# A change to a kernel

A Trainium2 kernel in raw Bass. Each change is traced through the code before it is run; then its result is given, and at the end why.

## The kernel

This version passes the check below. Parts that the changes do not touch are left out, as marked.

~~~python
from contextlib import ExitStack
import concourse.bass as bass
from concourse import mybir
F32 = mybir.dt.float32
F32R = mybir.dt.float32r
BF16 = mybir.dt.bfloat16
I32 = mybir.dt.int32
U32 = mybir.dt.uint32
ALU = mybir.AluOpType
ACT = mybir.ActivationFunctionType
AX = mybir.AxisListType
P = 128
B, S, D = 8, 512, 256
KD = D // P
TB = S // P
HEADS, DH = 16, 16
STRIP = 64
HC = HEADS * STRIP // P
PART = 32
# ... lines 20 to 23 left out
NE = 8
H = 512
KH = H // P
NT = B * TB
ROW = D + NE
AHEAD = 4
HIT_GROUP = NT // 4
TILES = (2 * B * S + NE * (P - 1)) // P
TW = TILES + TILES % 2
ROUTE_REST = 3240
BIG = 1.0e30
W1_AT, W2_AT, W3_AT = 0, KD * H, KD * H + KH * H
# ... lines 36 to 42 stand in the diff
UNITS = TB * HEADS
PAIR = 2
T_LAG, PV_LAG = 1, 2
INV_LAG, RT_LAG, NORM_LAG = 1, 2, 3
STEPS = UNITS // PAIR + NORM_LAG
def units_at(step):
    def units(n):
        return range(PAIR * n, PAIR * n + PAIR) if 0 <= PAIR * n < UNITS else ()
# ... lines 51 to 58 stand in the diff
           [(None, 0)] + [(("x1", t2), 0) for t2 in range(TB // 2)] +
           [(("h", t), piece) for t in range(TB) for piece in range(H_PIECES)] +
           [(("next", o), k) for o in range(KD) for k in range(KD)] +
           [(("ht", k), 0) for k in range(KD)] + [(("gate", 0), 0), (("softmax", 0), 0)])
def filler_at(step, feeds, leads):
    name, piece = FILLERS[step]
# ... lines 65 to 67 left out
def opening(attends, feeds):
# ... lines 69 to 80 left out
def psum_plan(attends, feeds, leads):
# ... lines 82 to 95 left out
    for step in range(STEPS):
        ss, ts, pvs, _, rt, _ = units_at(step) if attends else ((), (), (), None, None, None)
# ... lines 98 to 103 left out
        name, piece = filler_at(step, feeds, leads)
        if name is not None and piece == 0 and name[0] != "softmax":
            take(name, "filler")
        for pv in pvs:
# ... lines 108 to 111 left out
class Round:
    first_plan, first_uses = psum_plan(True, False, True)
    full_plan, full_uses = psum_plan(True, True, True)
    end_plan, end_uses = psum_plan(True, True, False)
    last_plan, last_uses = psum_plan(False, True, False)
    def __init__(self, b):
        first, end, last = (isinstance(b, int) and b == i for i in (0, B - 1, B))
        self.n = b
        self.b = None if last else b
        self.p = None if first else b - 1
        self.leads = not end and not last
        self.plan = (Round.first_plan if first else Round.end_plan if end else Round.last_plan if last
                     else Round.full_plan)
        self.opening = opening(not last, not first)
    def filler(self, step):
        return filler_at(step, self.p is not None, self.leads)
    def start(self, i, more=0):
        if isinstance(self.n, int) and self.n == 0:
            return more
        if isinstance(self.n, int) and self.n == B:
            return Round.total(i) - Round.last_uses[i] + more
        return self.n * Round.full_uses[i] + (Round.first_uses[i] - Round.full_uses[i] + more)
    @staticmethod
    def total(i):
        return Round.first_uses[i] + (B - 2) * Round.full_uses[i] + Round.end_uses[i] + Round.last_uses[i]
def build_kernel(nc, xT, x_cond_w, x_cond_b, itok, wq, wk, wv, wo, wi_t, wo_t, lora_c, lora_e,
# ... lines 138 to 140 left out
    wsplit = nc.dram_tensor("wsplit", [NE, P, 2, W_ALL], F32, kind="Internal").ap()
# ... lines 142 to 144 left out
    with outer:
        def sb(name, shape, dt, ctx=outer):
            return ctx.enter_context(nc.sbuf_tensor(name, shape, dt))
        def sem(name):
            return outer.enter_context(nc.semaphore(name))
        bank = [outer.enter_context(nc.psum_tensor(f"bank{i}", [P, 512], F32)) for i in range(8)]
# ... lines 151 to 177 stand in the diff
        wq_raw = sb("wq_raw", [P, KD, D], F32, part_a)
        wk_sb = sb("wk_sb", [P, KD, D], F32, part_a)
        wv_sb = sb("wv_sb", [P, KD, D], F32, part_a)
        wo_sb = sb("wo_sb", [P, KD, D], F32, part_a)
        sel_sb = sb("sel_sb", [P, 4, 4, P], F32R, part_a)
        nmax = sb("nmax", [P, 8], F32, part_a)
        rsum = sb("rsum", [P, 2, HEADS], F32, part_a)
# ... lines 185 to 197 left out
        with ExitStack() as shared:
            parts = sb("parts", [P, KD, 4, S], F32R, shared)
        hid_high = sb("hid_high", [P, KF, S], F32R, part_a)
# ... lines 201 to 206 stand in the diff
            x1t = sb("x1t", [P, KD, S], F32, shared)
        ht_sb = sb("ht_sb", [P, KD, S], F32, part_a)
# ... lines 209 to 212 left out
        gsum = sb("gsum", [P, TB], F32, part_a)
        ginv = sb("ginv", [P, TB], F32, part_a)
# ... lines 215 to 221 stand in the diff
        run_e = sb("run_e", [1, NE], I32)
        run_end = sb("run_end", [1, NE], I32)
        gather_id = sb("gather_id", [P, TILES], U32)
        scatter_id = sb("scatter_id", [P, TILES], U32)
        with ExitStack() as route:
# ... lines 227 to 231 left out
            hot = [sb(f"hot{c}", [P, NT, NE], F32, route) for c in range(2)]
            hots = sb("hots", [P, NT, NE], BF16, route)
# ... lines 234 to 239 stand in the diff
            s_j = sb("s_j", [P, 2, NT], F32, route)
            s_i = sb("s_i", [P, 2, NT], I32, route)
            hit_r = sb("hit_r", [P, 2, HIT_GROUP, P], F32R, route)
            hit_j = sb("hit_j", [P, 2, HIT_GROUP, TW], F32, route)
            hit_v = sb("hit_v", [P, 2, HIT_GROUP, TW], F32R, route)
            ids_f = sb("ids_f", [P, TILES], F32, route)
# ... lines 246 to 261 stand in the diff
        gid = sb("gid", [P, 1], U32)
        sid = sb("sid", [P, 1], U32)
# ... lines 264 to 278 left out
        full = [sem(f"bank{i}_filled") for i in range(8)]
        free = [sem(f"bank{i}_drained") for i in range(8)]
# ... lines 281 to 301 left out
        s_vzero = sem("s_vzero")
# ... lines 303 to 307 left out
        s_rconst = sem("s_rconst")
# ... lines 309 to 315 left out
        s_wpiece = sem("s_wpiece")
        s_whigh = sem("s_whigh")
# ... lines 318 to 323 stand in the diff
        s_xg = sem("s_xg")
        s_wsel = sem("s_wsel")
# ... lines 326 to 334 left out
        s_tick = sem("s_tick")
        s_add = sem("s_add")
        N_CONST, N_MID, N_RC = 5, 7, 5
        BX, BT1, BT2, BL1, BL2, BL3 = 0, 1, 2, 3, 4, 5
# ... lines 339 to 342 left out
        def drained(eng, name, rd):
            i, k = rd.plan[name]
            eng.wait_ge(free[i], rd.start(i, k + 2))
        def vacant(eng, name, rd, after=()):
            least = {rd.plan[name][0]: rd.plan[name][1] + 1}
            for other in after:
                i, k = rd.plan[other]
                least[i] = max(least.get(i, 0), k + 2)
            for i, v in least.items():
                eng.wait_ge(free[i], rd.start(i, v))
        def at(name, rd):
            return bank[rd.plan[name][0]]
        def done(ins, name, rd):
            ins.then_inc(full[rd.plan[name][0]], 1)
        def taken(ins, name, rd):
            ins.then_inc(free[rd.plan[name][0]], 1)
# ... lines 359 to 369 left out
        def _(sp):
# ... lines 371 to 448 left out
            sp.dma_start(mask_f[:, :], maskd).then_inc(s_const, 16)
            sp.dma_start(sel_f[:, :, :, :], sel).then_inc(s_sel_f, 16)
            sp.dma_start(wo_sb[:, :, :], wo).then_inc(s_mid, 16)
# ... lines 452 to 458 left out
            sp.dma_start(gb_sb[:, :], gate_b.partition_broadcast(P)).then_inc(s_mid, 16)
            turn(Round(0))
# ... lines 461 to 480 stand in the diff
            sp.wait_ge(s_wsplit, 32 * NE * W_PIECES)
# ... lines 482 to 487 stand in the diff
                    sp.wait_ge(full[BL3], v_out)
                    sp.sem_inc(s_tick, 1)
                if r >= 1:
                    sp.wait_ge(s_w, 16 * r)
                sp.dma_start(wst[:, (r + 1) % W_SLOTS, :, :].bitcast(F32),
                             wsplit[bass.ds(e_run, 1), :, :, :].rearrange("o p h n -> (o p) h n")).then_inc(s_w, 16)
            sp.wait_ge(s_w, 16 * NE)
            sp.wait_ge(s_add, 16 * TILES)
        @block.tensor
        def _(pe):
            for i in range(8):
                pe.sem_inc(free[i], 1)
            def mm(*a, **k):
                return nc.tensor.matmul(*a, **k)
            def product(rd, n, piece=None):
# ... lines 503 to 561 left out
                elif what == "hid":
# ... lines 563 to 567 left out
                    for k in range(KD) if piece is None else (piece,):
                        cols = slice(m * P, (m + 1) * P)
# ... lines 570 to 606 left out
            def turn(rd):
# ... lines 608 to 617 left out
                for step in range(STEPS):
                    n_fill, piece = rd.filler(step)
# ... lines 620 to 623 left out
                    ss, ts, pvs, _, rt, _ = units_at(step)
# ... lines 625 to 644 left out
                    if rt is not None:
                        n = ("rt", rt)
                        pe.wait_ge(s_rrep, b * TB + (rt + 1))
                        vacant(pe, n, rd)
                        for k in range(KD):
                            ins = nc.tensor.transpose(at(n, rd)[:, k * P:(k + 1) * P],
                                                      rrep[:, k * P:(k + 1) * P], id_f[:, :])
# ... lines 652 to 671 stand in the diff
            with pe.Fori(1, B - 1) as b:
                turn(Round(b))
# ... lines 674 to 676 left out
            pe.wait_ge(s_rconst, 16 * N_RC)
            pe.wait_ge(free[PRE_BANK], before_b[PRE_BANK] + 1)
# ... lines 679 to 685 left out
            ins.then_inc(full[PRE_BANK], 1)
            pe.wait_ge(free[ID_BANK], before_b[ID_BANK] + 1)
            for n in range(2 * NT // HIT_GROUP):
                pe.wait_ge(s_hit_r, n + 1)
                pe.wait_ge(s_hit_v, n + 1)
                for t in range(HIT_GROUP):
                    ins = mm(bank[ID_BANK][:, 0:TW], hit_r[:, n % 2, t, :], hit_v[:, n % 2, t, :],
# ... lines 693 to 705 stand in the diff
                pe.wait_ge(s_xg, 16 * j + 16)
                pe.wait_ge(free[BX], up(BX, j))
                for k in range(KD):
                    ins = nc.tensor.transpose(bank[BX][:, k * P:(k + 1) * P], xg[:, k * P:(k + 1) * P], id_f[:, :])
                ins.then_inc(full[BX], 1)
            def g_trans(j, g, s_g, bt):
                pe.wait_ge(s_g, j + 1)
                pe.wait_ge(free[bt], up(bt, j))
                for k in range(KH):
                    ins = nc.tensor.transpose(bank[bt][:, k * P:(k + 1) * P], g[:, k * P:(k + 1) * P], id_f[:, :])
                ins.then_inc(full[bt], 1)
            def dense(dst, high, low, where, first, width, ks):
                for k in range(ks):
                    cols = slice(first + k * width, first + (k + 1) * width)
                    w_h, w_l = (wst[:, bass.ds(where, 1), part, cols].rearrange("p o n -> p (o n)") for part in (0, 1))
                    mm(dst, high[:, k, :], w_h, start=(k == 0), stop=False)
# ... lines 722 to 732 stand in the diff
                dense(bank[BL2][:, :], g1t_high, g1t_low, where, W2_AT, H, KH).then_inc(full[BL2], 1)
            def layer3(j, where):
                pe.wait_ge(free[BT2], up(BT2, j) + 1)
# ... lines 736 to 766 stand in the diff
                if what == "cond" or what == "next" and piece == KD - 1:
                    if m == 0:
# ... lines 769 to 771 left out
                elif what in ("q", "k"):
                    filled(act, n, rd)
                    nc.scalar.copy(parts[:, m, 0 if what == "q" else 2, :], at(n, rd)[:, :]).then_inc(s_hi, 1)
# ... lines 775 to 783 stand in the diff
                elif what == "x1t":
                    drained(act, n, rd)
                    nc.scalar.copy(x_high[:, m, :], x1t[:, m, :]).then_inc(s_x_high, 1)
                    return
                elif what in ("fold_i", "fold_o"):
# ... lines 789 to 793 left out
                    nc.scalar.copy(dst, at(n, rd)[:, :]).then_inc(s_eff_high, 1)
                    return
                elif what == "hid" and piece in (None, KD - 1):
                    filled(act, n, rd)
                    nc.scalar.activation(hid_high[:, m, :], at(n, rd)[:, :], ACT.Relu).then_inc(s_hid_high, 1)
# ... lines 799 to 814 left out
            def turn(rd):
                b, p = rd.b, rd.p
                for n in rd.opening:
                    if p is None and n == ("q", 0):
                        act.wait_ge(s_const, 16 * N_CONST)
                        nc.scalar.copy(id_b[:, :], id_f[:, :])
                        nc.scalar.copy(mask_b[:, :], mask_f[:, :]).then_inc(s_idb, 1)
                        act.wait_ge(s_vzero, 1)
                    if p is None and n == ("qs", 0):
# ... lines 824 to 829 stand in the diff
                        if n_fill is not None:
                            take(rd, n_fill, piece)
                        continue
                    ss, ts, _, _, rt, _ = units_at(step)
                    for s in ss:
                        i, h = divmod(s, HEADS)
                        n = ("s", s)
                        act.wait_ge(s_max, b * UNITS + (s + 1))
# ... lines 838 to 854 stand in the diff
                        if rt > 0:
                            drained(act, ("pv", rt - 1), rd)
# ... lines 857 to 869 left out
            def high(j, i, dst, n, s_high):
                act.wait_ge(full[i], fl(i, j))
                nc.scalar.copy(dst[:, :, :].rearrange("p k t -> p (k t)"), bank[i][:, 0:n]).then_inc(s_high, 1)
            def step(p, has):
# ... lines 874 to 892 left out
        def _(dve):
# ... lines 894 to 898 left out
            def low_part(rd, n):
# ... lines 900 to 905 left out
                elif what in ("fold_i", "fold_o"):
                    dve.wait_ge(s_eff_high, p * FOLDS + (fold_index(n) + 1))
                    if what == "fold_i":
                        cols = slice(m % 2 * 512, (m % 2 + 1) * 512)
# ... lines 910 to 914 left out
            def take(rd, n, piece=None):
                what, m = n
                b, p = rd.b, rd.p
                if what in ("q", "k"):
# ... lines 919 to 921 left out
                    ins = V.scalar_tensor_tensor(parts[:, m, slot + 1, :], parts[:, m, slot, :].bitcast(F32), -1.0,
# ... lines 923 to 935 left out
                elif what == "x1t":
# ... lines 937 to 939 left out
                    ins = V.tensor_tensor(x1t[:, m, :], at(n, rd)[:, :], x_res[:, m, :], ALU.add)
                elif what == "hid" and piece in (None, KD - 1):
                    dve.wait_ge(s_hid_high, p * KF + (m + 1))
                    ins = V.scalar_tensor_tensor(hid_low[:, m, :], at(n, rd)[:, :], 0.0,
# ... lines 944 to 975 left out
            def turn(rd):
# ... lines 977 to 982 left out
                for step in range(STEPS):
                    n_fill, piece = rd.filler(step - 1) if step > 0 else (None, 0)
# ... lines 985 to 994 left out
                    if norm is not None:
                        n = ("pv", norm)
                        drained(dve, ("rt", norm), rd)
# ... lines 998 to 1001 left out
                    for t in ts:
                        if not on_act(t):
# ... lines 1004 to 1010 stand in the diff
                        drained(dve, ("s", inv * HEADS + HEADS - 1), rd)
                        V.reciprocal(rinv[:, :], rsum[:, inv % 2, :]).then_inc(s_chain, 1)
                        dve.wait_ge(s_chain, b * TB + (inv + 1))
                        V.tensor_copy(rrep[:, :].rearrange("p (h d) -> p h d", d=DH),
                                      rinv[:, :].unsqueeze(2).to_broadcast([P, HEADS, DH])).then_inc(s_rrep, 1)
# ... lines 1016 to 1024 left out
            def link(ins):
                links[0] += 1
                ins.then_inc(s_rchain, 1)
                dve.wait_ge(s_rchain, links[0])
            def over_e(ap):
                return ap.unsqueeze(2).to_broadcast([P, NT, NE])
            for i in range(8):
                dve.wait_ge(full[i], before_b[i])
                dve.wait_ge(free[i], before_b[i] + 1)
            dve.wait_ge(s_rconst, 16 * N_RC)
            link(V.memset(ones_b[:, :], 1.0))
# ... lines 1036 to 1042 stand in the diff
                link(V.tensor_tensor(rk[:, :, :], src[:, :, :], over_e(m1[:, :]), ALU.is_equal))
                link(V.tensor_tensor(rk[:, :, :], rk[:, :, :],
                                     thr_sb[:, 2 * NT:2 * NT + NE].unsqueeze(1).to_broadcast([P, NT, NE]), ALU.mult))
# ... lines 1046 to 1051 left out
            V.tensor_tensor(hots[:, :, :], hot[0][:, :, :], hot[1][:, :, :], ALU.add).then_inc(s_ohot, 1)
            dve.wait_ge(full[PRE_BANK], before_b[PRE_BANK] + 1)
            link(V.tensor_tensor(cmpt[:, :, :],
# ... lines 1055 to 1062 stand in the diff
            dve.wait_ge(free[PRE_BANK], before_b[PRE_BANK] + 2)
            for c in range(2):
                link(V.tensor_tensor(rk[:, :, :], hot[c][:, :, :], pre[:, :, :], ALU.mult))
                link(V.tensor_reduce(slot[:, :], rk[:, :, :], AX.X, ALU.add))
                link(V.tensor_copy(s_i[:, 0, :], slot[:, :]))
# ... lines 1068 to 1073 stand in the diff
                    dve.wait_ge(s_hitu, n - 1)
                V.tensor_tensor(hit_r[:, n % 2, :, :], iota_r_sb[:, :].unsqueeze(1).to_broadcast([P, HIT_GROUP, P]),
                                s_r[:, c, t0:t0 + HIT_GROUP].unsqueeze(2).to_broadcast([P, HIT_GROUP, P]),
                                ALU.is_equal).then_inc(s_hit_r, 1)
                if n >= 2:
                    dve.wait_ge(s_hit_v, n - 1)
# ... lines 1080 to 1117 stand in the diff
            for d in range(AHEAD):
                link(V.tensor_copy(etab[:, 0:TILES - d, d], expert_f[:, d:TILES]))
            dve.wait_ge(s_hitu, 2 * NT // HIT_GROUP)
            V.tensor_copy(ids_g[:, :], bank[ID_BANK][:, 0:TILES]).then_inc(free[ID_BANK], 1)
            dve.wait_ge(free[ID_BANK], before_b[ID_BANK] + 2)
# ... lines 1123 to 1135 left out
            def up(i, j):
                return before_c[i] + 1 + j
# ... lines 1138 to 1152 left out
            def step(p, has):
# ... lines 1154 to 1160 left out
                if has(p - 2):
                    dve.wait_ge(full[BL3], fl(BL3, p - 2))
                    V.tensor_tensor(y0[:, :], bank[BL3][:, 0:D], b3_sb[:, bass.ds(e[0], 1), :].rearrange("p o n -> p (o n)"),
                                    ALU.add).then_inc(free[BL3], 1)
                if has(p):
                    low(p, BT1, g1t_low, g1t_high, H, s_g1h)
                if has(p - 2):
                    dve.wait_ge(free[BL3], up(BL3, p - 2) + 1)
                    if not (isinstance(p, int) and p == 2):
                        dve.wait_ge(s_add, 16 * (p - 2))
                    V.tensor_scalar(y_sb[:, :], y0[:, :], wsel[:, bass.ds(p - 2, 1)], None, ALU.mult).then_inc(s_y, 1)
# ... lines 1172 to 1178 left out
            with dve.Fori(3, TILES - 1) as p:
                step(p, lambda j: True)
            for p in range(TILES - 1, TILES + 2):
# ... lines 1182 to 1209 stand in the diff
                pool.wait_ge(s_hit_j, n + 1)
                if n >= 2:
                    pool.wait_ge(s_hitu, n - 1)
                nc.gpsimd.tensor_tensor(hit_v[:, n % 2, :, :], hit_j[:, n % 2, :, :],
                                        tok_sb[:, t0:t0 + HIT_GROUP].unsqueeze(2).to_broadcast([P, HIT_GROUP, TW]),
                                        ALU.mult).then_inc(s_hit_v, 1)
            pool.wait_ge(s_route, 1)
            pool.wait_ge(s_hout, 16 * B + 1)
            pool.wait_ge(s_x1out, 16 * B + 1)
            def gather(j, vj1):
                nc.gpsimd.tensor_copy(gid[:, :], gather_id[:, bass.ds(j, 1)]).then_inc(s_gid, 1)
                pool.wait_ge(s_gid, vj1)
                pool.sem_inc(s_tick, 1)
                nc.gpsimd.indirect_dma_start(
                    xg[:, :], None, hrows, bass.IndirectOffsetOnAxis(ap=gid[:, 0:1], axis=0),
                    bounds_check=B * S - 1, oob_is_err=False).then_inc(s_xg, 16)
# ... lines 1226 to 1256 left out
def kernel(**inputs):
# ... lines 1258 to 1261 left out
    def chunked(w):
        n, k, m = w.shape
        return w.reshape(n, k // P, P, m).transpose(0, 2, 1, 3)
    def get(name):
        return _np.asarray(inputs[name])
# ... lines 1267 to 1269 left out
    data = {
        "xT": chunked(get("x").transpose(0, 2, 1)),
        "cond_w": chunked(get("L0_cond_weight").transpose(0, 2, 1)),
        "cond_b": get("L0_cond_bias").reshape(NE, KD, P).transpose(0, 2, 1),
        "itok": get("itok_B_0_7").reshape(1, B),
# ... lines 1275 to 1281 stand in the diff
        "lora_e": lora_rows(*(get("L0_cond2_experts_" + n) for n in ("wi_a", "wi_b", "wo_a", "wo_b"))),
        "gate_w": chunked(get("L0_ffn_gate_w")[None])[0],
# ... lines 1284 to 1295 left out
        "iota_r": _np.tile(iota, (P, 1)),
        "iota_t": _np.tile(_np.arange(TW, dtype=_np.float32), (P, 1)),
        "tok": (_np.arange(NT)[None, :] * P + _np.arange(P)[:, None] + 1).astype(_np.float32),
        "thr": _np.tile(_np.concatenate([_np.arange(2 * NT) * P, NE - _np.arange(NE), _np.tri(NE).reshape(-1),
# ... lines 1300 to 1313 left out
~~~

## The check

Each version is built for the chip and then run in the instruction-level simulator with its race detector on. The run must end, and the outputs must be finite and agree with the reference within bounds. A version can fail by a data race, a semaphore race, a deadlock, NaN or inf, wrong values, a read of memory that it has not written, or a refusal by the build. The simulator fills memory that was never written with NaN and refuses most reads of bytes that still belong to an earlier tile.

## Change 1, to the kernel above

~~~diff
--- before.py
+++ after.py
@@ -36,7 +36,8 @@
 W_ALL = W3_AT + KH * D
 W_PIECE = 512
 W_PIECES = W_ALL // W_PIECE
-W_STEP = 4
+W_OPENING = (0, 10)
+W_STEPS = (2, 8, 14, 19, 23, 28)
 W_SLOTS = 3
 RUN_AT = 2 * NT + NE
 PV_BANK = 6
@@ -51,8 +52,14 @@
     def tile(n):
         per = HEADS // PAIR
         return n // per if 0 <= n < UNITS // PAIR and n % per == per - 1 else None
-    return (units(step), units(step - T_LAG), units(step - PV_LAG),
+    def quad(n):
+        return range(PAIR * (n - 1), PAIR * (n + 1)) if n % 2 and 0 < PAIR * n < UNITS else ()
+    return (units(step), units(step - T_LAG), quad(step - PV_LAG),
             tile(step - INV_LAG), tile(step - RT_LAG), tile(step - NORM_LAG))
+PT_SLOTS = 6
+def place_of(h):
+    k, a, c = h // 8, h // 4 % 2, h % 4
+    return 8 * k + 2 * c + a
 HID_EARLY = 4
 H_PIECES = 4
 FILLERS = ([(("hid", j), k) for j in range(HID_EARLY, KF) for k in range(KD)] +
@@ -151,27 +158,22 @@
         id_f = sb("id_f", [P, P], F32)
         id_b = sb("id_b", [P, P], BF16)
         mask_b = sb("mask_b", [P, P], BF16)
-        mask_f = sb("mask_f", [P, P], F32)
         itok_sb = sb("itok_sb", [1, B], I32)
         gb_sb = sb("gb_sb", [P, NE], F32)
         logits = sb("logits", [P, NT, NE], F32)
-        tri_f = sb("tri_f", [P, P], F32)
-        iota_r_sb = sb("iota_r_sb", [P, P], F32)
-        iota_t_sb = sb("iota_t_sb", [P, TW], F32)
-        tok_sb = sb("tok_sb", [P, NT], F32)
-        thr_sb = sb("thr_sb", [P, RUN_AT + NE * NE + NE + 1], F32)
         attn = ExitStack()
         with attn:
             q_sb = sb("q_sb", [P, HC, S], F32R, attn)
             k_sb = sb("k_sb", [P, HC, S], F32R, attn)
-            v_sb = sb("v_sb", [P, TB, HEADS // 2, 2, 2, DH], F32, attn)
+            v_sb = sb("v_sb", [P, TB, HEADS, 2, DH], F32, attn)
             probs = sb("probs", [P, 4, S], F32, attn)
-            probs_t = sb("probs_t", [P, 4, S], F32, attn)
+            probs_t = sb("probs_t", [P, PT_SLOTS, S], F32, attn)
             x_in = sb("x_in", [P, KD, S], F32, attn)
             cond = sb("cond", [P, KD, S], F32, attn)
         with ExitStack() as weights:
             wst = sb("wst", [P, W_SLOTS, 2, W_ALL], F32R, weights)
         attn_space = sb("attn_space", [P, 2, 2, W_ALL], F32)
+        behind_attn = sb("behind_attn", [P, PT_SLOTS - 4, S], F32)
         x_res = sb("x_res", [P, KD, S], F32, part_a)
         wc_sb = sb("wc_sb", [P, KD, D], F32, part_a)
         bc_sb = sb("bc_sb", [P, KD], F32, part_a)
@@ -201,6 +203,8 @@
         with ExitStack() as shared:
             sel_f = sb("sel_f", [P, 4, 4, P], F32, shared)
         hid_low = sb("hid_low", [P, KF, S], F32R, part_a)
+        with ExitStack() as shared:
+            mask_f = sb("mask_f", [P, P], F32, shared)
         x1_sb = sb("x1_sb", [P, TB, D], F32, part_a)
         h_sb = sb("h_sb", [P, TB, ROW], F32, part_a)
         with ExitStack() as shared:
@@ -215,7 +219,12 @@
         w_rest = sb("w_rest", [P, W_PIECE], F32, part_a)
         w_high = sb("w_high", [P, W_PIECE], F32R, part_a)
         part_a.close()
-        weight_space = sb("weight_space", [P, 2, W_ALL], F32)
+        weight_space = sb("weight_space", [P, 2 * W_ALL - (PT_SLOTS - 4) * S], F32)
+        tri_f = sb("tri_f", [P, P], F32)
+        iota_r_sb = sb("iota_r_sb", [P, P], F32)
+        iota_t_sb = sb("iota_t_sb", [P, TW], F32)
+        tok_sb = sb("tok_sb", [P, NT], F32)
+        thr_sb = sb("thr_sb", [P, RUN_AT + NE * NE + NE + 1], F32)
         etab = sb("etab", [1, TILES, AHEAD], I32)
         slots = sb("slots", [1, TILES, AHEAD], I32)
         nwait = sb("nwait", [1, TILES], I32)
@@ -234,6 +243,7 @@
             pre = sb("pre", [P, NT, NE], F32, route)
             cmpt = sb("cmpt", [P, NE, NT * 2], F32, route)
             ntile = sb("ntile", [P, NE], F32, route)
+            sums = sb("sums", [P, NE, NE], F32, route)
             tbase = sb("tbase", [P, NE + 1], F32, route)
             slot = sb("slot", [P, NT], F32, route)
             s_r = sb("s_r", [P, 2, NT], F32, route)
@@ -246,16 +256,18 @@
             ids_g = sb("ids_g", [P, TILES], F32, route)
             starts = sb("starts", [1, TILES, NE - 1], F32, route)
             expert_f = sb("expert_f", [1, TILES], F32, route)
-            tb9 = sb("tb9", [1, NE + 1], F32, route)
             used = sb("used", [1, NE], F32, route)
             nth = sb("nth", [1, NE], F32, route)
             sq = sb("sq", [1, NE, NE], F32, route)
             sq2 = sb("sq2", [1, NE, NE], F32, route)
             run_f = sb("run_f", [1, 2, NE], F32, route)
+            sq3 = sb("sq3", [1, NE, NE], F32, route)
+            sq4 = sb("sq4", [1, NE, NE], F32, route)
+            begun2 = sb("begun2", [1, TILES, NE], F32, route)
             begun = sb("begun", [1, TILES, NE], F32, route)
             nrun = sb("nrun", [1, TILES], F32, route)
             turns = sb("turns", [1, 2, TILES], F32, route)
-            place = sb("place", [1, TILES], F32, route)
+            place = sb("place", [1, 2, TILES], F32, route)
         xg = sb("xg", [P, ROW], F32)
         xgt_high = sb("xgt_high", [P, KD, P], F32R)
         xgt_low = sb("xgt_low", [P, KD, P], F32R)
@@ -318,6 +330,7 @@
         s_wlow = sem("s_wlow")
         s_wsplit = sem("s_wsplit")
         s_runs = sem("s_runs")
+        s_slots = sem("s_slots")
         s_w = sem("s_w")
         s_bias = sem("s_bias")
         s_gid = sem("s_gid")
@@ -461,20 +474,17 @@
             with sp.Fori(1, B - 1) as b:
                 turn(Round(b))
             turn(Round(B - 1), last=True)
-            sp.dma_start(tri_f[:, :], tri).then_inc(s_rconst, 16)
-            sp.dma_start(iota_r_sb[:, :], iota_r).then_inc(s_rconst, 16)
-            sp.dma_start(iota_t_sb[:, :], iota_t).then_inc(s_rconst, 16)
-            sp.dma_start(tok_sb[:, :], tok).then_inc(s_rconst, 16)
-            sp.dma_start(thr_sb[:, :], thr).then_inc(s_rconst, 16)
-            for i in range(8):
-                sp.wait_ge(full[i], Round(B).start(i))
-                sp.wait_ge(free[i], Round(B).start(i) + 1)
             turn(Round(B))
             sp.wait_ge(s_x1out, 16 * B + 1)
             sp.wait_ge(s_hout, 16 * B + 1)
             for i in range(8):
                 sp.wait_ge(full[i], before_b[i])
                 sp.wait_ge(free[i], before_b[i] + 1)
+            sp.dma_start(tri_f[:, :], tri).then_inc(s_rconst, 16)
+            sp.dma_start(iota_r_sb[:, :], iota_r).then_inc(s_rconst, 16)
+            sp.dma_start(iota_t_sb[:, :], iota_t).then_inc(s_rconst, 16)
+            sp.dma_start(tok_sb[:, :], tok).then_inc(s_rconst, 16)
+            sp.dma_start(thr_sb[:, :], thr).then_inc(s_rconst, 16)
             sp.dma_start(b1_sb[:, :, :].rearrange("p e d -> p (e d)"), b1.partition_broadcast(P)).then_inc(s_bias, 16)
             sp.dma_start(b2_sb[:, :, :].rearrange("p e d -> p (e d)"), b2.partition_broadcast(P)).then_inc(s_bias, 16)
             sp.dma_start(b3_sb[:, :, :].rearrange("p e d -> p (e d)"), b3.partition_broadcast(P)).then_inc(s_bias, 16)
@@ -482,6 +492,8 @@
             sp.wait_ge(s_runs, 1)
             for r in range(NE):
                 e_run = sp.value_load(run_e[0:1, r:r + 1], min_val=0, max_val=NE - 1)
+                if r == W_SLOTS:
+                    sp.wait_ge(s_runs, 2)
                 if r >= W_SLOTS:
                     v_end = sp.value_load(run_end[0:1, r - W_SLOTS:r - W_SLOTS + 1], min_val=0, max_val=TILES)
                     v_out = sp.snap(v_end + before_c[BL3])
@@ -652,20 +664,23 @@
                         done(ins, n, rd)
                     if n_fill is not None:
                         product(rd, n_fill, piece)
-                    for pv in pvs:
-                        i, h = divmod(pv, HEADS)
+                    if pvs:
+                        i, h0 = divmod(pvs[0], HEADS)
                         n = ("pv", i)
-                        if h == 0:
-                            vacant(pe, n, rd, [("t", pv)])
+                        if h0 == 0:
+                            vacant(pe, n, rd, [("t", pv) for pv in pvs])
                         else:
-                            drained(pe, ("t", pv), rd)
-                        r, col = PART * (h % 8 // 2), P * (h // 8)
+                            for pv in pvs[2:]:
+                                drained(pe, ("t", pv), rd)
+                        k, half = divmod(h0 // 4, 2)
                         for kb in range(i + 1):
-                            ins = mm(at(n, rd)[r:r + PART, col:col + P],
-                                     v_sb[:, kb, h // 2, h % 2, :, :].rearrange("p a d -> p (a d)"),
-                                     probs_t[:, pv % 4, kb * P:(kb + 1) * P],
-                                     start=(h % 2 == 0 and kb == 0), stop=(h % 2 == 1 and kb == i))
-                        if h == HEADS - 1:
+                            for pv in pvs:
+                                h, c = pv % HEADS, pv % 4
+                                ins = mm(at(n, rd)[PART * c:PART * (c + 1), k * P:(k + 1) * P],
+                                         v_sb[:, kb, h, :, :].rearrange("p a d -> p (a d)"),
+                                         probs_t[:, pv % PT_SLOTS, kb * P:(kb + 1) * P],
+                                         start=(half == 0 and kb == 0), stop=(half == 1 and kb == i))
+                        if h0 + 4 == HEADS:
                             done(ins, n, rd)
             turn(Round(0))
             pe.wait_ge(s_mid, 16 * N_MID)
@@ -693,13 +708,15 @@
                              start=(n == 0 and t == 0), stop=(n == 2 * NT // HIT_GROUP - 1 and t == HIT_GROUP - 1))
                 ins.then_inc(s_hitu, 1)
             pe.wait_ge(s_route, 1)
-            s_regs = [pe.alloc_register(f"pe_slot{d}") for d in range(3)]
-            def places(p):
-                j = p - 2
-                at_ = bass.ds(max(j, 0), 1) if isinstance(j, int) else bass.ds(j, 1)
-                pe.load(s_regs, slots[0:1, at_, 0:3].rearrange("p o d -> p (o d)"))
-                e = [pe.snap(reg, min_val=0, max_val=W_SLOTS - 1) for reg in s_regs]
-                return [None] * -j + e if isinstance(j, int) and j < 0 else e
+            pe.wait_ge(s_slots, 1)
+            s_regs = [pe.alloc_register(f"pe_slot{d}") for d in range(AHEAD)]
+            def places(j):
+                pe.load(s_regs, slots[0:1, bass.ds(j, 1), :].rearrange("p o d -> p (o d)"))
+                return [pe.snap(reg, min_val=0, max_val=W_SLOTS - 1) for reg in s_regs[:3]]
+            def place_of_tile(j):
+                return pe.value_load(slots[0:1, j, 0:1], min_val=0, max_val=W_SLOTS - 1)
+            def loads_until(j):
+                return pe.value_load(nwait[0:1, bass.ds(j, 1)], min_val=16, max_val=16 * NE)
             def up(i, j):
                 return before_c[i] + 1 + j
             def x_trans(j):
@@ -722,11 +739,10 @@
                     mm(dst, high[:, k, :], w_l, start=False, stop=False)
                     ins = mm(dst, low[:, k, :], w_h, start=False, stop=(k == ks - 1))
                 return ins
-            def layer1(p, where):
-                v_w = pe.value_load(nwait[0:1, bass.ds(p, 1)], min_val=16, max_val=16 * NE)
+            def layer1(j, where, v_w):
                 pe.wait_ge(s_w, v_w)
                 pe.sem_inc(s_tick, 1)
-                pe.wait_ge(free[BX], up(BX, p) + 1)
+                pe.wait_ge(free[BX], up(BX, j) + 1)
                 dense(bank[BL1][:, :], xgt_high, xgt_low, where, W1_AT, H, KD).then_inc(full[BL1], 1)
             def layer2(j, where):
                 pe.wait_ge(free[BT1], up(BT1, j) + 1)
@@ -736,31 +752,40 @@
                 pe.wait_ge(free[BL3], up(BL3, j))
                 dense(bank[BL3][:, 0:D], g2t_high, g2t_low, where, W3_AT, D, KH).then_inc(full[BL3], 1)
             def step(p, has):
-                where = places(p)
-                if has(p):
-                    layer1(p, where[2])
-                if has(p + 1):
-                    x_trans(p + 1)
-                if has(p - 1):
-                    layer2(p - 1, where[1])
+                if isinstance(p, int) and p < 2:
+                    at3, at2, at1 = None, place_of_tile(p), place_of_tile(p + 1)
+                else:
+                    at3, at2, at1 = places(p - 2)
+                v_w = loads_until(p + 1) if has(p + 1) else None
                 if has(p):
                     g_trans(p, g1, s_g1, BT1)
                 if has(p - 2):
-                    layer3(p - 2, where[0])
+                    layer3(p - 2, at3)
                 if has(p - 1):
                     g_trans(p - 1, g2, s_g2, BT2)
+                if has(p + 1):
+                    layer1(p + 1, at1, v_w)
+                if has(p + 2):
+                    x_trans(p + 2)
+                if has(p):
+                    layer2(p, at2)
             def some(j):
                 return 0 <= j < TILES
             x_trans(0)
+            layer1(0, place_of_tile(0), loads_until(0))
+            x_trans(1)
             for p in (0, 1):
                 step(p, some)
-            with pe.Fori(2, TILES - 1) as p:
+            with pe.Fori(2, TILES - 2) as p:
                 step(p, lambda j: True)
-            for p in range(TILES - 1, TILES + 2):
+            for p in range(TILES - 2, TILES + 2):
                 step(p, some)
         @block.scalar
         def _(act):
             act.sem_inc(s_x1out, 1)
+            def cast(b, n):
+                act.wait_ge(s_wpiece, b * (16 * W_PIECES) + 16 * (n + 1))
+                nc.scalar.copy(w_high[:, :], w_rest[:, :]).then_inc(s_whigh, 1)
             def take(rd, n, piece=None):
                 what, m = n
                 b, p = rd.b, rd.p
@@ -775,9 +800,10 @@
                     return
                 elif what == "v":
                     filled(act, n, rd)
-                    v_ps = at(n, rd)[:, :].rearrange("p (t s e d) -> p t s e d", t=2, e=2, d=DH)
-                    nc.scalar.copy(v_sb[:, 2 * m:2 * m + 2, :, 0, 0, :], v_ps[:, :, :, 0, :])
-                    ins = nc.scalar.copy(v_sb[:, 2 * m:2 * m + 2, :, 1, 1, :], v_ps[:, :, :, 1, :])
+                    v_ps = at(n, rd)[:, :].rearrange("p (q a c d) -> p q a c d", a=2, c=4, d=DH)
+                    v_to = v_sb[:, 2 * m:2 * m + 2, :, :, :].rearrange("p t (k a c) s d -> p (t k) a c s d", a=2, c=4)
+                    for half in range(2):
+                        ins = nc.scalar.copy(v_to[:, :, half, :, half, :], v_ps[:, :, half, :, :])
                 elif what == "qs":
                     filled(act, n, rd)
                     ins = nc.scalar.copy(q_sb[:, m, :], at(n, rd)[:, :])
@@ -824,6 +850,8 @@
                         act.wait_ge(s_sel_f, 16)
                         nc.scalar.copy(sel_sb[:, :, :, :], sel_f[:, :, :, :]).then_inc(s_sel, 1)
                     take(rd, n)
+                    if b is not None and rd.opening.index(n) in W_OPENING:
+                        cast(b, W_OPENING.index(rd.opening.index(n)))
                 for step in range(STEPS):
                     n_fill, piece = rd.filler(step)
                     if b is None:
@@ -838,17 +866,16 @@
                         if h == 0 and i >= 2:
                             act.wait_ge(s_rrep, b * TB + (i - 1))
                         taken(nc.scalar.activation(probs[:, s % 4, 0:(i + 1) * P], at(n, rd)[:, 0:(i + 1) * P], ACT.Exp,
-                                                   bias=nmax[:, s % 8:s % 8 + 1], accum_out=rsum[:, i % 2, h:h + 1]),
+                                                   bias=nmax[:, s % 8:s % 8 + 1], accum_out=rsum[:, i % 2, place_of(h):place_of(h) + 1]),
                               n, rd)
                     for t in ts:
                         if on_act(t):
                             n = ("t", t)
                             w = (t // HEADS + 1) * P
                             filled(act, n, rd)
-                            taken(nc.scalar.copy(probs_t[:, t % 4, 0:w], at(n, rd)[:, 0:w]), n, rd)
-                    if step % W_STEP == W_STEP - 1 and step // W_STEP < W_PIECES:
-                        act.wait_ge(s_wpiece, b * (16 * W_PIECES) + 16 * (step // W_STEP + 1))
-                        nc.scalar.copy(w_high[:, :], w_rest[:, :]).then_inc(s_whigh, 1)
+                            taken(nc.scalar.copy(probs_t[:, t % PT_SLOTS, 0:w], at(n, rd)[:, 0:w]), n, rd)
+                    if step in W_STEPS:
+                        cast(b, len(W_OPENING) + W_STEPS.index(step))
                     if rt is not None:
                         n = ("rt", rt)
                         filled(act, n, rd)
@@ -1004,7 +1031,7 @@
                             n = ("t", t)
                             w = (t // HEADS + 1) * P
                             filled(dve, n, rd)
-                            taken(V.tensor_copy(probs_t[:, t % 4, 0:w], at(n, rd)[:, 0:w]), n, rd)
+                            taken(V.tensor_copy(probs_t[:, t % PT_SLOTS, 0:w], at(n, rd)[:, 0:w]), n, rd)
                     if n_fill is not None:
                         take(rd, n_fill, piece)
                     if inv is not None:
@@ -1036,7 +1063,7 @@
             link(V.tensor_copy(tri_sb[:, :], tri_f[:, :]))
             link(V.memset(etab[:, :, :], 0))
             link(V.memset(slots[:, :, :], 0))
-            link(V.memset(tbase[:, :], 0.0))
+            link(V.memset(tbase[:, 0:1], 0.0))
             for c in range(2):
                 src = logits if c == 0 else lg2
                 link(V.tensor_reduce(m1[:, :], src[:, :, :], AX.X, ALU.max))
@@ -1055,8 +1082,10 @@
                                  bank[PRE_BANK][:, NT * NE:(NT + 1) * NE].unsqueeze(2).to_broadcast([P, NE, 2 * NT]),
                                  thr_sb[:, 0:2 * NT].unsqueeze(1).to_broadcast([P, NE, 2 * NT]), ALU.is_gt))
             link(V.tensor_reduce(ntile[:, :], cmpt[:, :, :], AX.X, ALU.add))
-            for e in range(NE):
-                link(V.tensor_tensor(tbase[:, e + 1:e + 2], tbase[:, e:e + 1], ntile[:, e:e + 1], ALU.add))
+            lower = thr_sb[:, RUN_AT:RUN_AT + NE * NE].rearrange("p (r e) -> p r e", e=NE)
+            index = thr_sb[0:1, RUN_AT + NE * NE:RUN_AT + NE * NE + NE + 1]
+            link(V.tensor_tensor(sums[:, :, :], ntile[:, :].unsqueeze(1).to_broadcast([P, NE, NE]), lower, ALU.mult))
+            link(V.tensor_reduce(tbase[:, 1:NE + 1], sums[:, :, :], AX.X, ALU.add))
             V.scalar_tensor_tensor(pre[:, :, :], tbase[:, 0:NE].unsqueeze(1).to_broadcast([P, NT, NE]), float(P),
                                    bank[PRE_BANK][:, 0:NT * NE].rearrange("p (t e) -> p t e", e=NE),
                                    ALU.mult, ALU.add).then_inc(free[PRE_BANK], 1)
@@ -1068,6 +1097,21 @@
                 link(V.tensor_scalar(s_i[:, 1, :], s_i[:, 0, :], 7, None, ALU.arith_shift_right))
                 link(V.tensor_copy(s_j[:, c, :], s_i[:, 1, :]))
                 link(V.scalar_tensor_tensor(s_r[:, c, :], s_j[:, c, :], -float(P), slot[:, :], ALU.mult, ALU.add))
+            def by_tile(ap):
+                return ap.unsqueeze(1).to_broadcast([1, TILES, NE])
+            def by_row(ap):
+                return ap.unsqueeze(1).to_broadcast([1, NE, NE])
+            def by_col(ap):
+                return ap.unsqueeze(2).to_broadcast([1, NE, NE])
+            link(V.memset(tbase[0:1, NE:NE + 1], float(TILES)))
+            link(V.tensor_tensor(used[:, :], tbase[0:1, 1:NE + 1], tbase[0:1, 0:NE], ALU.is_gt))
+            link(V.tensor_tensor(sq[:, :, :], by_row(used[:, :]), lower[0:1, :, :], ALU.mult))
+            link(V.tensor_reduce(nth[:, :], sq[:, :, :], AX.X, ALU.add))
+            link(V.tensor_tensor(sq2[:, :, :], by_row(nth[:, :]), by_col(index[:, 1:NE + 1]), ALU.is_equal))
+            link(V.tensor_tensor(sq3[:, :, :], sq2[:, :, :], by_row(used[:, :]), ALU.mult))
+            link(V.tensor_tensor(sq4[:, :, :], sq3[:, :, :], by_row(index[:, 0:NE]), ALU.mult))
+            link(V.tensor_reduce(run_f[:, 0, :], sq4[:, :, :], AX.X, ALU.add))
+            V.tensor_copy(run_e[:, :], run_f[:, 0, :]).then_inc(s_runs, 1)
             for n in range(2 * NT // HIT_GROUP):
                 c, t0 = divmod(n * HIT_GROUP, NT)
                 if n >= 2:
@@ -1080,38 +1124,20 @@
                 V.tensor_tensor(hit_j[:, n % 2, :, :], iota_t_sb[:, :].unsqueeze(1).to_broadcast([P, HIT_GROUP, TW]),
                                 s_j[:, c, t0:t0 + HIT_GROUP].unsqueeze(2).to_broadcast([P, HIT_GROUP, TW]),
                                 ALU.is_equal).then_inc(s_hit_j, 1)
-            def by_tile(ap):
-                return ap.unsqueeze(1).to_broadcast([1, TILES, NE])
-            def by_row(ap):
-                return ap.unsqueeze(1).to_broadcast([1, NE, NE])
-            def by_col(ap):
-                return ap.unsqueeze(2).to_broadcast([1, NE, NE])
-            lower = thr_sb[0:1, RUN_AT:RUN_AT + NE * NE].rearrange("p (r e) -> p r e", e=NE)
-            index = thr_sb[0:1, RUN_AT + NE * NE:RUN_AT + NE * NE + NE + 1]
-            link(V.memset(tb9[:, NE:NE + 1], float(TILES)))
-            link(V.tensor_copy(tb9[:, 0:NE], tbase[0:1, 0:NE]))
-            link(V.tensor_tensor(used[:, :], tb9[:, 1:NE + 1], tb9[:, 0:NE], ALU.is_gt))
-            link(V.tensor_tensor(sq[:, :, :], by_row(used[:, :]), lower, ALU.mult))
-            link(V.tensor_reduce(nth[:, :], sq[:, :, :], AX.X, ALU.add))
-            link(V.tensor_tensor(sq[:, :, :], by_row(nth[:, :]), by_col(index[:, 1:NE + 1]), ALU.is_equal))
-            link(V.tensor_tensor(sq[:, :, :], sq[:, :, :], by_row(used[:, :]), ALU.mult))
-            link(V.tensor_tensor(sq2[:, :, :], sq[:, :, :], by_row(index[:, 0:NE]), ALU.mult))
-            link(V.tensor_reduce(run_f[:, 0, :], sq2[:, :, :], AX.X, ALU.add))
-            link(V.tensor_tensor(sq2[:, :, :], sq[:, :, :], by_row(tb9[:, 1:NE + 1]), ALU.mult))
-            link(V.tensor_reduce(run_f[:, 1, :], sq2[:, :, :], AX.X, ALU.add))
-            link(V.tensor_copy(run_end[:, :], run_f[:, 1, :]))
-            V.tensor_copy(run_e[:, :], run_f[:, 0, :]).then_inc(s_runs, 1)
+            link(V.tensor_tensor(sq[:, :, :], sq3[:, :, :], by_row(tbase[0:1, 1:NE + 1]), ALU.mult))
+            link(V.tensor_reduce(run_f[:, 1, :], sq[:, :, :], AX.X, ALU.add))
+            V.tensor_copy(run_end[:, :], run_f[:, 1, :]).then_inc(s_runs, 1)
             link(V.tensor_tensor(begun[:, :, :], iota_t_sb[0:1, 0:TILES].unsqueeze(2).to_broadcast([1, TILES, NE]),
-                                 by_tile(tb9[:, 0:NE]), ALU.is_ge))
-            link(V.tensor_tensor(begun[:, :, :], begun[:, :, :], by_tile(used[:, :]), ALU.mult))
-            link(V.tensor_reduce(nrun[:, :], begun[:, :, :], AX.X, ALU.add))
-            link(V.tensor_scalar(turns[:, 0, :], nrun[:, :], 3.0, -3.0, ALU.is_ge, ALU.mult))
+                                 by_tile(tbase[0:1, 0:NE]), ALU.is_ge))
+            link(V.tensor_tensor(begun2[:, :, :], begun[:, :, :], by_tile(used[:, :]), ALU.mult))
+            link(V.tensor_reduce(nrun[:, :], begun2[:, :, :], AX.X, ALU.add))
+            V.tensor_scalar(turns[:, 0, :], nrun[:, :], 3.0, -3.0, ALU.is_ge, ALU.mult)
             link(V.tensor_scalar(turns[:, 1, :], nrun[:, :], 6.0, -3.0, ALU.is_ge, ALU.mult))
-            link(V.tensor_tensor(place[:, :], nrun[:, :], turns[:, 0, :], ALU.add))
-            link(V.tensor_tensor(place[:, :], place[:, :], turns[:, 1, :], ALU.add))
-            for d in range(3):
-                link(V.tensor_copy(slots[:, 0:TILES - d, d], place[:, d:TILES]))
-            link(V.tensor_scalar(nwait[:, :], nrun[:, :], 16.0, None, ALU.mult))
+            link(V.tensor_tensor(place[:, 0, :], nrun[:, :], turns[:, 0, :], ALU.add))
+            link(V.tensor_tensor(place[:, 1, :], place[:, 0, :], turns[:, 1, :], ALU.add))
+            for d, ahead in enumerate((0, 2, 3)):
+                V.tensor_copy(slots[:, 0:TILES - ahead, d], place[:, 1, ahead:TILES])
+            V.tensor_scalar(nwait[:, :], nrun[:, :], 16.0, None, ALU.mult).then_inc(s_slots, 1)
             link(V.tensor_tensor(starts[:, :, :], iota_t_sb[0:1, 0:TILES].unsqueeze(2).to_broadcast([1, TILES, NE - 1]),
                                  tbase[0:1, 1:NE].unsqueeze(1).to_broadcast([1, TILES, NE - 1]), ALU.is_ge))
             link(V.tensor_reduce(expert_f[:, :], starts[:, :, :], AX.X, ALU.add))
@@ -1182,28 +1208,7 @@
                 step(p, some)
         @block.gpsimd
         def _(pool):
-            nc.gpsimd.memset(v_sb[:, :, :, :, :, :].rearrange("p t s e a d -> p (t s e a d)"), 0.0).then_inc(s_vzero, 1)
-            def split(b, piece):
-                n = b * W_PIECES + piece
-                cols = slice(piece * W_PIECE, (piece + 1) * W_PIECE)
-                if piece or not isinstance(b, int) or b:
-                    pool.wait_ge(s_wsplit, n * 32)
-                    pool.sem_inc(s_tick, 1)
-                pool.dma_start(w_rest[:, :], w_all[bass.ds(b, 1), :, cols].rearrange("o p n -> (o p) n")
-                               ).then_inc(s_wpiece, 16)
-                pool.wait_ge(s_whigh, n + 1)
-                nc.gpsimd.tensor_tensor(w_rest[:, :], w_rest[:, :], w_high[:, :].bitcast(F32), ALU.subtract
-                                        ).then_inc(s_wlow, 1)
-                pool.wait_ge(s_wlow, n + 1)
-                pool.sem_inc(s_tick, 1)
-                for part, src in enumerate((w_high[:, :].bitcast(F32), w_rest[:, :])):
-                    pool.dma_start(wsplit[bass.ds(b, 1), :, part, cols].rearrange("o p n -> (o p) n"), src
-                                   ).then_inc(s_wsplit, 16)
-            for piece in range(W_PIECES):
-                split(0, piece)
-            with pool.Fori(1, B) as b:
-                for piece in range(W_PIECES):
-                    split(b, piece)
+            nc.gpsimd.memset(v_sb[:, :, :, :, :].rearrange("p t h a d -> p (t h a d)"), 0.0).then_inc(s_vzero, 1)
             pool.wait_ge(s_rconst, 16 * N_RC)
             for n in range(2 * NT // HIT_GROUP):
                 t0 = n * HIT_GROUP % NT
@@ -1275,7 +1280,7 @@
         "wq": chunked(get("L0_attn_W_Q")[None])[0],
         "wk": chunked(get("L0_attn_W_K")[None])[0],
         "wv": chunked(get("L0_attn_W_V")[None])[0],
-        "wo": chunked(get("L0_attn_W_o")[None])[0],
+        "wo": chunked(get("L0_attn_W_o").reshape(KD, 2, 4, DH, D).transpose(0, 2, 1, 3, 4).reshape(1, D, D))[0],
         "wi_t": chunked(get("L0_cond2_wi").T[None])[0],
         "wo_t": chunked(get("L0_cond2_wo").T[None])[0],
         "lora_c": lora_rows(*(get("L0_cond2_common_" + n) for n in ("wi_a", "wi_b", "wo_a", "wo_b"))),
~~~

### Trace

1. Hunks, in order.
 - Constants: `W_STEP` becomes `W_OPENING = (0, 10)` and `W_STEPS` (six entries).
 - `units_at`: PV work comes in quads. `PT_SLOTS = 6` and `place_of` are new.
 - SBUF: five routing constants move behind `weight_space`. `v_sb` is reshaped, `probs_t` gets 6 slots, and `behind_attn` is new. `mask_f` moves under `shared`, and `weight_space` shrinks.
 - Route scratch: `sums`, `sq3`, `sq4`, `begun2` and a wider `place` arrive; `tb9` goes. Semaphore `s_slots` is new.
 - SP: the constant loads move after the last round, and `s_runs` is waited at 1 and then 2.
 - PE: PV matmuls go by quad, and the expert pipeline is reordered with new register loads.
 - ACT: `cast(b, n)` is new, called in the opening and in the steps; the v copy, rsum column and probs_t slot change.
 - DVE: probs_t slot, tile bases and the run/slot arithmetic change.
 - Pool: the v_sb memset is reshaped; `split` and its two groups of calls are removed.
 - Host: the rows of `wo` are permuted.

2. Piece count. `W_ALL` = 2*512 + 4*512 + 4*256 = 4096, so `W_PIECES` = 8. The new casts number 2 + 6 = 8 per round, n = 0..7. The old rule `step % 4 == 3` gave steps 3..31, also 8. Whether the opening has an index 10 depends on left-out lines. The consumer count otherwise matches.

3. SBUF layout. The attn tensors per partition are q 16384, k 16384, v 4*16*2*16*4 = 8192, probs 8192, probs_t 12288, x_in 4096 and cond 4096, in total 69632 bytes. `attn_space` is 65536 and `behind_attn` 2*512*4 = 4096, again 69632. `wst` is 3*2*4096*4 = 98304. `weight_space` is (8192 - 1024)*4 = 28672, and 69632 + 28672 = 98304. The overlay is exact, and the moved constants lie past it. Those constants may overlie part_a, but their DMAs are now issued after the `full`/`free`, `s_x1out` and `s_hout` waits.

4. PV quads. `quad(n)` is nonempty for odd n: n=1 gives 0..3, n=3 gives 4..7, n=31 gives 60..63. At step 3 PE runs pv 0..3, with transposes up to t=5 in slots 0..5. Is slot 0 overwritten early? t=6 goes to slot 0, transposed at step 4, after the PV matmuls of step 3 in PE program order. The Trainium skill's TensorE page says matmuls complete in program order, and the copy waits on `filled` for that transpose. t=8 in slot 2 follows at step 5, likewise. At the tail, t=62 and 63 are in slots 2 and 3, read by the last quad. Slots close.

5. Bits in the PV bank. Each quad writes four quadrants c = 0..3, column block k. `start` is set for half 0, kb 0; half 1 accumulates onto it. k=1 opens only after k=0 is finished in that bank and quadrant. The PSUM page says `first_mm` clears bits and not data, per bank and quadrant, so the finished k=0 sums stay. No partial sum is lost.

6. Head layout. Head h = 8k + 4a + c lands at row 32c + 16a + d. The v copy puts half a at `s = a`: `v_to[:, :, half, :, half, :]` and `v_ps[:, :, half, :, :]` are both [P, 4, 4, 16]. Host `wo` goes from (k,a,c,d) to (k,c,a,d), the same row order. `place_of(h)` = 8k + 2c + a matches the 16-wide groups of `rrep`. All three agree, for example h=5: k=0, a=1, c=1, row 48, place 3.

7. Weight split, the producers. The new ACT code is `act.wait_ge(s_wpiece, b * (16 * W_PIECES) + 16 * (n + 1))`, followed by the copy of `w_rest` into `w_high`. For b=0, n=0 it waits for 16. Who raises `s_wpiece`? In the earlier code it was `pool.dma_start(w_rest[:, :], ...).then_inc(s_wpiece, 16)` inside `split`. That function and `split(0, piece)` and `split(b, piece)` are all in the removed lines.

8. Could an added line raise it instead? The added lines on SP are the five constant loads (`s_rconst`) and the second `s_runs` wait. The added lines on PE, ACT and DVE raise `s_whigh`, `s_runs`, `s_slots` and the bank semaphores. No plus line holds `.then_inc(s_wpiece`. The hunk offsets also leave no room for an unprinted hunk that changes the number of lines: the Pool hunk moves from 1182 to 1208 (+26) and shrinks by 21, and the next stands at 1275 to 1280 (+5).

9. Could an unprinted, unchanged line raise it? The earlier Pool code produced exactly 16 per piece, with `pool.wait_ge(s_whigh, n + 1)` and SP waiting for `32 * NE * W_PIECES` = 2048 on `s_wsplit`. Pool's two stores per piece give 2*16*8*8 = 2048. A second producer could have made the `s_wpiece` threshold true before that piece had landed in `w_rest`, and that kernel passed. The printed producer was the complete one.

10. Following the run. In Round 0 ACT goes through `rd.opening`. At index 0 it executes `take(rd, n)`, then `cast(0, 0)` since 0 is in `W_OPENING`, and waits for `s_wpiece >= 16` with the value 0. ACT stops there. It never serves the rest of the opening or the Exp of step 0, so PE and DVE stop at bank waits, and SP cannot finish its turn. Pool does the memset and then waits `s_rconst >= 80`, whose DMAs SP now issues only after the last round. Nothing can release ACT.

11. A second blocking place independent of the first: SP's `sp.wait_ge(s_wsplit, 2048)` has lost its producers too, since both stores into `wsplit` were in `split`. Even without the ACT wait no weight would load.

12. Remaining places. `turns[:, 0, :]` is written without a link, and the next op is linked; the place addition reads it after that later op's completion. `slots` and `nwait` are issued without links, with the increment of `s_slots` on the last. The VectorE queue is strict FIFO by the skill's PSUM page; whether the race detector accepts this need not be settled, as this code waits on bank counts from all rounds and is never reached. `slots[..., 3]` is loaded but only the memset zero is there, and it is not snapped. PE `places` loads four registers from four columns, a matching count.

13. Weighing. Layout, PV grouping and head permutation close. The removal of `split` leaves `s_wpiece` and `s_wsplit` without increments, and ACT meets the first such wait in the opening of round 0 on every schedule. `w_rest` is never read unwritten, because the wait stands before the copy. The routing question of step 12 lies far behind. The expected failure is a hang, with ACT waiting on `s_wpiece`.

Verdict before the run: it deadlocks (chance of passing: 2 in 100).

### Result

The version deadlocked.

~~~text
DeadlockException: Deadlock detected!
simulate(): machine quiescent with 9 timeline(s) still parked — deadlock:
  The program has branches, so an instruction said to be still to come may never run.
  Core 0: ACT is stuck at I-5060 (TensorCopy, kernel.py:788): s_wpiece (Sem151) is 0 and must be >= 16. Nothing found on this core adds to it.
  Core 0: DVE is stuck at I-6279 (EventSemaphore, just before kernel.py:949): s_hi (Sem133) is 0 and must be >= 1. ACT I-5068 (TensorCopy, kernel.py:799) would add 1, but comes 5 instructions after I-5060, where ACT is stuck; 11 more instructions would add to it.
  Core 0: PL is stuck at I-8136 (EventSemaphore, just before kernel.py:1218): s_rconst (Sem143) is 0 and must be >= 80. SP I-303 (DMACopy, kernel.py:483) would add 16, but comes 82 instructions after I-112, where SP is stuck; 4 more instructions would add to it.
  Core 0: PE is stuck at I-521 (EventSemaphore, just before kernel.py:513): s_idb (Sem132) is 0 and must be >= 1. ACT I-5065 (TensorCopy, kernel.py:847) would add 1, but comes 3 instructions after I-5060, where ACT is stuck.
  Core 0: SP is stuck at I-112 (EventSemaphore, just before kernel.py:390): bank1_drained (Sem109) is 1 and must be >= 2. DVE I-6293 (TensorCopy, kernel.py:953) would add 1, but comes 9 instructions after I-6279, where DVE is stuck; 99 more instructio
~~~

## Trying a fix

Steps 7 to 11 found this fault. ACT's I-5060 wants `s_wpiece` >= 16 and finds 0, with nothing on the core adding to it, because `split` and its calls are gone. DVE, PE, SP and PL are parked behind ACT. Pool must again load, subtract and store all 64 pieces.

~~~diff
--- before.py
+++ after.py
@@ -1210,4 +1210,25 @@
         def _(pool):
             nc.gpsimd.memset(v_sb[:, :, :, :, :].rearrange("p t h a d -> p (t h a d)"), 0.0).then_inc(s_vzero, 1)
+            def split(b, piece):
+                n = b * W_PIECES + piece
+                cols = slice(piece * W_PIECE, (piece + 1) * W_PIECE)
+                if piece or not isinstance(b, int) or b:
+                    pool.wait_ge(s_wsplit, n * 32)
+                    pool.sem_inc(s_tick, 1)
+                pool.dma_start(w_rest[:, :], w_all[bass.ds(b, 1), :, cols].rearrange("o p n -> (o p) n")
+                               ).then_inc(s_wpiece, 16)
+                pool.wait_ge(s_whigh, n + 1)
+                nc.gpsimd.tensor_tensor(w_rest[:, :], w_rest[:, :], w_high[:, :].bitcast(F32), ALU.subtract
+                                        ).then_inc(s_wlow, 1)
+                pool.wait_ge(s_wlow, n + 1)
+                pool.sem_inc(s_tick, 1)
+                for part, src in enumerate((w_high[:, :].bitcast(F32), w_rest[:, :])):
+                    pool.dma_start(wsplit[bass.ds(b, 1), :, part, cols].rearrange("o p n -> (o p) n"), src
+                                   ).then_inc(s_wsplit, 16)
+            for piece in range(W_PIECES):
+                split(0, piece)
+            with pool.Fori(1, B) as b:
+                for piece in range(W_PIECES):
+                    split(b, piece)
             pool.wait_ge(s_rconst, 16 * N_RC)
             for n in range(2 * NT // HIT_GROUP):
~~~

Each piece again adds 16 to `s_wpiece` and 32 to `s_wsplit`. Eight casts a round over eight rounds answer 64 pieces, and the stores reach 2048. The wait on `s_wsplit` before each load also protects `w_high` from the next cast. Two things could still fail behind the old hang: the opening must have an index 10, which likely holds, and the moved constants and unlinked VectorE writes meet the race detector for the first time. Passing is likely. Chance of passing: 88 in 100.

The patched version failed with a data race.

~~~text
RaceCondition: Single-core race (core 0)
WRITE(begun) without proper synchronization with prior op WRITE(b1_sb) that updates s_bias to 16, but this WRITE only waited on s_bias >= 0. The prior op is SDMA packets on HWDGE queue of SP (qSPDynamicHW) engines 0,1,2,3,4,5,6,7,8,9,10,11,12,13,14,15 (#83 on engine 0).
Prior Instruction I-308 :  SP DMACopy out=[dt.float32@b1_sb_set:[[4096, 128], [1, 4096]]] in=[dt.float32@in_b1_set:[[0, 128], [1, 4096]]] queue=qSPDynamicHW mode=Copy oob_is_err=True cce_op=AluOpType.bypass single_packet=False ant_dge_precooked=True  update:S[s_bias]+=16
Current Instruction I-7776 : DVE TensorTensor out=[dt.float32@begun_set:[[568, 1], [1, 568]]] in=[dt.float32@iota_t_sb_set:[[72, 1], [1, 71], [0, 8]], dt.float32@tbase_set:[[9, 1], [0, 71], [1, 8]]] op=AluOpType.is_ge  update:S[s_rchain]++1
~~~

### A second try, on top of the first

The run shows the first fault gone: routing runs, and a second fault that the hang hid now shows. DVE's I-7776 writes `begun` while SP's I-308 may still be filling `b1_sb`; the message gives it only `s_bias` >= 0. The kernel before the change issued that load just as early, so its route scratch must have ended before `b1_sb`. The change adds `sums`, `sq3` and `sq4` (256 bytes each), `begun2` (71*8*4 = 2272) and 284 bytes to `place`, and drops `tb9` (36): 3288 bytes more, unpadded. Nothing printed moves the bias tensors back; `ROUTE_REST` likely sets that gap, but its use is left out. A repair must make the scratch no larger than before. Reusing dead scratch does so without moving a later address, whereas a wait on SP would hold back the weight loads.

~~~diff
--- before.py
+++ after.py
@@ -244,5 +244,4 @@
             cmpt = sb("cmpt", [P, NE, NT * 2], F32, route)
             ntile = sb("ntile", [P, NE], F32, route)
-            sums = sb("sums", [P, NE, NE], F32, route)
             tbase = sb("tbase", [P, NE + 1], F32, route)
             slot = sb("slot", [P, NT], F32, route)
@@ -262,11 +261,8 @@
             sq2 = sb("sq2", [1, NE, NE], F32, route)
             run_f = sb("run_f", [1, 2, NE], F32, route)
-            sq3 = sb("sq3", [1, NE, NE], F32, route)
-            sq4 = sb("sq4", [1, NE, NE], F32, route)
-            begun2 = sb("begun2", [1, TILES, NE], F32, route)
             begun = sb("begun", [1, TILES, NE], F32, route)
             nrun = sb("nrun", [1, TILES], F32, route)
             turns = sb("turns", [1, 2, TILES], F32, route)
-            place = sb("place", [1, 2, TILES], F32, route)
+            place = sb("place", [1, TILES], F32, route)
         xg = sb("xg", [P, ROW], F32)
         xgt_high = sb("xgt_high", [P, KD, P], F32R)
@@ -1085,6 +1081,6 @@
             lower = thr_sb[:, RUN_AT:RUN_AT + NE * NE].rearrange("p (r e) -> p r e", e=NE)
             index = thr_sb[0:1, RUN_AT + NE * NE:RUN_AT + NE * NE + NE + 1]
-            link(V.tensor_tensor(sums[:, :, :], ntile[:, :].unsqueeze(1).to_broadcast([P, NE, NE]), lower, ALU.mult))
-            link(V.tensor_reduce(tbase[:, 1:NE + 1], sums[:, :, :], AX.X, ALU.add))
+            link(V.tensor_tensor(cmpt[:, :, 0:NE], ntile[:, :].unsqueeze(1).to_broadcast([P, NE, NE]), lower, ALU.mult))
+            link(V.tensor_reduce(tbase[:, 1:NE + 1], cmpt[:, :, 0:NE], AX.X, ALU.add))
             V.scalar_tensor_tensor(pre[:, :, :], tbase[:, 0:NE].unsqueeze(1).to_broadcast([P, NT, NE]), float(P),
                                    bank[PRE_BANK][:, 0:NT * NE].rearrange("p (t e) -> p t e", e=NE),
@@ -1109,7 +1105,7 @@
             link(V.tensor_reduce(nth[:, :], sq[:, :, :], AX.X, ALU.add))
             link(V.tensor_tensor(sq2[:, :, :], by_row(nth[:, :]), by_col(index[:, 1:NE + 1]), ALU.is_equal))
-            link(V.tensor_tensor(sq3[:, :, :], sq2[:, :, :], by_row(used[:, :]), ALU.mult))
-            link(V.tensor_tensor(sq4[:, :, :], sq3[:, :, :], by_row(index[:, 0:NE]), ALU.mult))
-            link(V.tensor_reduce(run_f[:, 0, :], sq4[:, :, :], AX.X, ALU.add))
+            link(V.tensor_tensor(sq2[:, :, :], sq2[:, :, :], by_row(used[:, :]), ALU.mult))
+            link(V.tensor_tensor(sq[:, :, :], sq2[:, :, :], by_row(index[:, 0:NE]), ALU.mult))
+            link(V.tensor_reduce(run_f[:, 0, :], sq[:, :, :], AX.X, ALU.add))
             V.tensor_copy(run_e[:, :], run_f[:, 0, :]).then_inc(s_runs, 1)
             for n in range(2 * NT // HIT_GROUP):
@@ -1125,17 +1121,17 @@
                                 s_j[:, c, t0:t0 + HIT_GROUP].unsqueeze(2).to_broadcast([P, HIT_GROUP, TW]),
                                 ALU.is_equal).then_inc(s_hit_j, 1)
-            link(V.tensor_tensor(sq[:, :, :], sq3[:, :, :], by_row(tbase[0:1, 1:NE + 1]), ALU.mult))
+            link(V.tensor_tensor(sq[:, :, :], sq2[:, :, :], by_row(tbase[0:1, 1:NE + 1]), ALU.mult))
             link(V.tensor_reduce(run_f[:, 1, :], sq[:, :, :], AX.X, ALU.add))
             V.tensor_copy(run_end[:, :], run_f[:, 1, :]).then_inc(s_runs, 1)
             link(V.tensor_tensor(begun[:, :, :], iota_t_sb[0:1, 0:TILES].unsqueeze(2).to_broadcast([1, TILES, NE]),
                                  by_tile(tbase[0:1, 0:NE]), ALU.is_ge))
-            link(V.tensor_tensor(begun2[:, :, :], begun[:, :, :], by_tile(used[:, :]), ALU.mult))
-            link(V.tensor_reduce(nrun[:, :], begun2[:, :, :], AX.X, ALU.add))
+            link(V.tensor_tensor(begun[:, :, :], begun[:, :, :], by_tile(used[:, :]), ALU.mult))
+            link(V.tensor_reduce(nrun[:, :], begun[:, :, :], AX.X, ALU.add))
             V.tensor_scalar(turns[:, 0, :], nrun[:, :], 3.0, -3.0, ALU.is_ge, ALU.mult)
             link(V.tensor_scalar(turns[:, 1, :], nrun[:, :], 6.0, -3.0, ALU.is_ge, ALU.mult))
-            link(V.tensor_tensor(place[:, 0, :], nrun[:, :], turns[:, 0, :], ALU.add))
-            link(V.tensor_tensor(place[:, 1, :], place[:, 0, :], turns[:, 1, :], ALU.add))
+            link(V.tensor_tensor(place[:, :], nrun[:, :], turns[:, 0, :], ALU.add))
+            link(V.tensor_tensor(place[:, :], place[:, :], turns[:, 1, :], ALU.add))
             for d, ahead in enumerate((0, 2, 3)):
-                V.tensor_copy(slots[:, 0:TILES - ahead, d], place[:, 1, ahead:TILES])
+                V.tensor_copy(slots[:, 0:TILES - ahead, d], place[:, ahead:TILES])
             V.tensor_scalar(nwait[:, :], nrun[:, :], 16.0, None, ALU.mult).then_inc(s_slots, 1)
             link(V.tensor_tensor(starts[:, :, :], iota_t_sb[0:1, 0:TILES].unsqueeze(2).to_broadcast([1, TILES, NE - 1]),
~~~

The scratch falls back to 36 bytes below its size before the change, so its end no longer reaches `b1_sb`. Each reused tensor is dead when rewritten: `cmpt` after `ntile`, `sq` after `nth`; the in-place products of `sq2`, `begun` and `place` are linked, and the earlier kernel multiplied and added in place too. What remains is the unseen part: unlinked `slots` and `turns` writes, and the shifted expert loop on PE. Both look sound. Chance of passing: 84 in 100.

The patched version passed the check.

The run confirms that both faults are gone in the simulator; the patched version was not run on a chip. The patch cures them. It gives up `sums`, `sq3`, `sq4`, `begun2` and the second row of `place`. The second try's "must make the scratch no larger" is too strong: placing `b1_sb` further back, or ordering its load, could also serve. Its reading of `ROUTE_REST` is a guess at left-out lines.

## Why change 1 failed

The first rule comes from the code and the message: a wait whose increments have been removed is never met. Before the change, Pool's `split` supplied one load for every cast on ACT and two stores for SP's later wait.

The second rule comes from the race message and the printed declarations of the scratch; the declaration of `b1_sb` is left out, so its distance from the scratch is inferred. Where no wait, drain or barrier orders a DMA's write against an engine's compute on scratch, the two must not share bytes. Before the change only the size of the route scratch did this, as inferred from the earlier pass; no semaphore ordered VectorE's routing work against the bias loads. The added scratch used up that distance. The hang hid the overlap, because no engine came as far as routing.

A chip would hang too on the missing increments (not run): the debugging page lists unsatisfiable semaphore waits as a cause of kernel hangs.

The trace in hindsight. The trace's forecast of a hang was right. Steps 7 to 10 decided it.

Step 10 is false in one clause: "PE and DVE stop at bank waits". The message shows PE waiting for `s_idb` >= 1 and DVE for `s_hi` >= 1; the engine at a bank semaphore is SP. Step 8's list of raised semaphores is incomplete: the added `link(...)` lines on DVE also raise `s_rchain`. None of them raises `s_wpiece`, so its conclusion holds.

Step 11 named SP's wait for 2048 on `s_wsplit` as a second blocking place; restoring `split` removed it as well. The race was missed. Step 1 listed the added route scratch, but step 3 summed only the attention and weight overlays, so "Layout" in step 13 did not close. The first try's forecast, at 88 in 100, did not count the scratch either.

The pass settles, for the simulator only, step 12's doubt about the unlinked `turns` and `slots` writes, since the patched version keeps them. Step 2 left the opening's length to left-out lines, and step 9 inferred a sole producer; the message bears the latter out.

To carry over. When a change removes a block from one engine's program, list every semaphore the block raised and look for each remaining or newly added wait on it. Here `s_wpiece` and `s_wsplit` both kept waiters and lost their increments. When a change adds scratch to an overlaid region, sum the region again and check which later tensor is loaded there without a wait.
